# FP8 linear stage: output scaling of the previous pair of rows interleaved with the Vector engine's FP8 rounding steps

A Trainium2 kernel in raw Bass, reviewed for correctness before it was run.

## The reference

~~~python
import numpy as np
import jax
import jax.numpy as jnp
def _softmax(x, axis=-1):
    return jax.nn.softmax(x, axis=axis)
def _gelu(x):
    return jax.nn.gelu(x, approximate=True)
def _silu(x):
    return jax.nn.silu(x)
def _sigmoid(x):
    return jax.nn.sigmoid(x)
def _layernorm(x, axis=-1, eps=1e-05):
    m = jnp.mean(x, axis=axis, keepdims=True)
    v = jnp.var(x, axis=axis, keepdims=True)
    return (x - m) / jnp.sqrt(v + eps)
def _scatter_add(tgt, idx, src, axis=0):
    return tgt.at[idx].add(src)
def _segment_sum(src, seg, n):
    return jax.ops.segment_sum(src, seg, n)
kernel_name = 'mk_flamingo_gated_d2_seqx_r4_421506'
def setup_inputs(seed: int=0):
    np.random.seed(seed)
    _w = jnp.asarray
    def _rec_inputs():
        import jax
        import jax.numpy as jnp
        _rk = jax.random.key(seed)
        x = -0.0002928 + 1 * jax.random.normal(jax.random.fold_in(_rk, 1), (16, 128, 256), jnp.float32)
        _lenS = 128 - jax.random.randint(jax.random.fold_in(_rk, 7), (16,), 0, max(1, 128 // 4) + 1, jnp.int32)
        _lenS2 = 128 - jax.random.randint(jax.random.fold_in(_rk, 8), (16,), 0, max(1, 128 // 4) + 1, jnp.int32)
        _ctx_1024P = jax.random.normal(jax.random.fold_in(_rk, 11), (16, 16, 256), jnp.float32)
        _ctx_1024c = jax.random.dirichlet(jax.random.fold_in(_rk, 511), 0.3 * jnp.ones((16,), jnp.float32), (16, 128))
        _ctx_1024t = jnp.einsum('bsk,bkd->bsd', _ctx_1024c, _ctx_1024P)
        _ctx_1024t = _ctx_1024t * jax.lax.rsqrt(jnp.mean(jnp.square(_ctx_1024t)) + 1e-12) * 0.953939
        ctx_1024 = -1.39393e-06 + 0.999914 * (_ctx_1024t + 0.3 * jax.random.normal(jax.random.fold_in(_rk, 611), (16, 128, 256), jnp.float32))
        itok_BxSx2_0_63 = jax.random.randint(jax.random.fold_in(_rk, 12), (16, 128, 2), 0, 64, jnp.int32)
        _g = jax.random.normal(jax.random.fold_in(_rk, 9001), (2, 2), jnp.float32)
        _g = jnp.sign(_g) * jnp.maximum(jnp.abs(_g), 1.0) + (_g == 0) * 1.0
        g_xattn = _g[0]
        g_ffn = _g[1]
        return (x, ctx_1024, itok_BxSx2_0_63, g_xattn, g_ffn)
    x, ctx_1024, itok_BxSx2_0_63, g_xattn, g_ffn = _rec_inputs()
    def _L0_xattn_setup():
        import jax, jax.numpy as jnp
        import numpy as np
        ROPE_BASE = 100.0
        def _rope1d(tok, pos1d, base=ROPE_BASE):
            d = tok.shape[-1]
            inv_freq = 1.0 / base ** (jnp.arange(0, d, 2, dtype=jnp.float32) / d)
            ang = pos1d.astype(jnp.float32)[..., None] * inv_freq
            ang = jnp.concatenate([ang, ang], axis=-1)
            cos = jnp.cos(ang)[:, None]
            sin = jnp.sin(ang)[:, None]
            x1, x2 = jnp.split(tok, 2, axis=-1)
            rot = jnp.concatenate([-x2, x1], axis=-1)
            return tok * cos + rot * sin
        def _rope2d(tok, pos):
            ty, tx = jnp.split(tok, 2, axis=-1)
            ty = _rope1d(ty, pos[..., 0])
            tx = _rope1d(tx, pos[..., 1])
            return jnp.concatenate([ty, tx], axis=-1)
        key = jax.random.key(seed)
        ks = jax.random.split(key, 16)
        B, Nq, Nk, dim, H = (2, 512, 512, 256, 16)
        s = dim ** (-0.5)
        inp = {'query': jax.random.normal(ks[0], (B, Nq, dim), jnp.float32), 'key': jax.random.normal(ks[1], (B, Nk, dim), jnp.float32), 'value': jax.random.normal(ks[2], (B, Nk, dim), jnp.float32), 'Wq': jax.random.normal(ks[3], (dim, dim), jnp.float32) * s, 'bq': jnp.zeros((dim,), jnp.float32), 'Wk': jax.random.normal(ks[4], (dim, dim), jnp.float32) * s, 'bk': jnp.zeros((dim,), jnp.float32), 'Wv': jax.random.normal(ks[5], (dim, dim), jnp.float32) * s, 'bv': jnp.zeros((dim,), jnp.float32), 'Wp': jax.random.normal(ks[6], (dim, dim), jnp.float32) * s, 'bp': jnp.zeros((dim,), jnp.float32), 'qpos': jax.random.randint(ks[7], (B, Nq, 2), 0, 64, jnp.int64 if jax.config.jax_enable_x64 else jnp.int32), 'kpos': jax.random.randint(ks[8], (B, Nk, 2), 0, 64, jnp.int64 if jax.config.jax_enable_x64 else jnp.int32), 'num_cls': 1}
        return inp
    _L0_xattn_all = _L0_xattn_setup()
    _L0_xattn_in = {k: v for k, v in _L0_xattn_all.items() if k in ('Wq', 'bq', 'Wk', 'bk', 'Wv', 'bv', 'Wp', 'bp')}
    del _L0_xattn_all
    def _L0_ffn_setup():
        import jax, jax.numpy as jnp
        import numpy as np
        B, T, C, I, E = (4, 512, 256, 704, 7)
        def _swiglu(h, w1, w2, w3):
            return jax.nn.silu(h @ w1.T) * (h @ w3.T) @ w2.T
        key = jax.random.key(seed)
        ks = jax.random.split(key, 9)
        sc_c = 1.0 / np.sqrt(C)
        sc_i = 1.0 / np.sqrt(I)
        return {'x': jax.random.normal(ks[0], (B, T, C), jnp.float32), 'router_w': jax.random.normal(ks[1], (E, C), jnp.float32) * sc_c, 'routing_bias': jnp.zeros((E,), jnp.float32), 'sw1': jax.random.normal(ks[2], (I, C), jnp.float32) * sc_c, 'sw2': jax.random.normal(ks[3], (C, I), jnp.float32) * sc_i, 'sw3': jax.random.normal(ks[4], (I, C), jnp.float32) * sc_c, 'ew1': jax.random.normal(ks[5], (E, I, C), jnp.float32) * sc_c, 'ew2': jax.random.normal(ks[6], (E, C, I), jnp.float32) * sc_i, 'ew3': jax.random.normal(ks[7], (E, I, C), jnp.float32) * sc_c}
    _L0_ffn_all = _L0_ffn_setup()
    _L0_ffn_in = {k: v for k, v in _L0_ffn_all.items() if k in ('router_w', 'routing_bias', 'sw1', 'sw2', 'sw3', 'ew1', 'ew2', 'ew3')}
    del _L0_ffn_all
    def _L1_xattn_setup():
        import jax, jax.numpy as jnp
        import numpy as np
        EPS = 1e-05
        def layer_norm(x, g, b):
            mu = jnp.mean(x, axis=-1, keepdims=True)
            var = jnp.var(x, axis=-1, keepdims=True)
            return (x - mu) * jax.lax.rsqrt(var + EPS) * g + b
        key = jax.random.key(seed)
        ks = jax.random.split(key, 8)
        dim, heads, dim_head = (256, 16, 64)
        inner = heads * dim_head
        b, n, m = (8, 1024, 64)
        s = dim ** (-0.5)
        return {'x': jax.random.normal(ks[0], (b, n, dim), jnp.float32), 'latents': jax.random.normal(ks[1], (b, m, dim), jnp.float32), 'ln_m_g': jnp.ones((dim,), jnp.float32), 'ln_m_b': jnp.zeros((dim,), jnp.float32), 'ln_l_g': jnp.ones((dim,), jnp.float32), 'ln_l_b': jnp.zeros((dim,), jnp.float32), 'Wq': jax.random.normal(ks[2], (dim, inner), jnp.float32) * s, 'Wkv': jax.random.normal(ks[3], (dim, 2 * inner), jnp.float32) * s, 'Wout': jax.random.normal(ks[4], (inner, dim), jnp.float32) * s}
    _L1_xattn_all = _L1_xattn_setup()
    _L1_xattn_in = {k: v for k, v in _L1_xattn_all.items() if k in ('ln_m_g', 'ln_m_b', 'ln_l_g', 'ln_l_b', 'Wq', 'Wkv', 'Wout')}
    del _L1_xattn_all
    def _L1_ffn_setup():
        import jax, jax.numpy as jnp
        import numpy as np
        FP8_MAX = 448.0
        def quant_fp8(x):
            amax = jnp.max(jnp.abs(x)).astype(jnp.float32)
            scale = jnp.minimum(FP8_MAX / jnp.maximum(amax, 1e-12), FP8_MAX)
            x_fp8 = jnp.clip(x * scale, -FP8_MAX, FP8_MAX).astype(jnp.float8_e4m3fn)
            return (x_fp8, 1.0 / scale)
        key = jax.random.key(seed)
        k1, k2, k3 = jax.random.split(key, 3)
        B, S, IN, OUT = (4, 2048, 256, 256)
        input = jax.random.normal(k1, (B, S, IN), dtype=jnp.float32)
        bound = 1.0 / np.sqrt(IN)
        weight = jax.random.uniform(k2, (OUT, IN), dtype=jnp.float32, minval=-bound, maxval=bound)
        bias = jax.random.uniform(k3, (OUT,), dtype=jnp.float32, minval=-bound, maxval=bound)
        return {'input': input, 'weight': weight, 'bias': bias}
    _L1_ffn_all = _L1_ffn_setup()
    _L1_ffn_in = {k: v for k, v in _L1_ffn_all.items() if k in ('weight', 'bias')}
    del _L1_ffn_all
    return {'x': x, 'ctx_1024': ctx_1024, 'itok_BxSx2_0_63': itok_BxSx2_0_63, 'g_xattn': g_xattn, 'g_ffn': g_ffn, 'L0_xattn_Wq': _L0_xattn_in['Wq'], 'L0_xattn_bq': _L0_xattn_in['bq'], 'L0_xattn_Wk': _L0_xattn_in['Wk'], 'L0_xattn_bk': _L0_xattn_in['bk'], 'L0_xattn_Wv': _L0_xattn_in['Wv'], 'L0_xattn_bv': _L0_xattn_in['bv'], 'L0_xattn_Wp': _L0_xattn_in['Wp'], 'L0_xattn_bp': _L0_xattn_in['bp'], 'L0_ffn_router_w': _L0_ffn_in['router_w'], 'L0_ffn_routing_bias': _L0_ffn_in['routing_bias'], 'L0_ffn_sw1': _L0_ffn_in['sw1'], 'L0_ffn_sw2': _L0_ffn_in['sw2'], 'L0_ffn_sw3': _L0_ffn_in['sw3'], 'L0_ffn_ew1': _L0_ffn_in['ew1'], 'L0_ffn_ew2': _L0_ffn_in['ew2'], 'L0_ffn_ew3': _L0_ffn_in['ew3'], 'L1_xattn_ln_m_g': _L1_xattn_in['ln_m_g'], 'L1_xattn_ln_m_b': _L1_xattn_in['ln_m_b'], 'L1_xattn_ln_l_g': _L1_xattn_in['ln_l_g'], 'L1_xattn_ln_l_b': _L1_xattn_in['ln_l_b'], 'L1_xattn_Wq': _L1_xattn_in['Wq'], 'L1_xattn_Wkv': _L1_xattn_in['Wkv'], 'L1_xattn_Wout': _L1_xattn_in['Wout'], 'L1_ffn_weight': _L1_ffn_in['weight'], 'L1_ffn_bias': _L1_ffn_in['bias']}
def reference(x, ctx_1024, itok_BxSx2_0_63, g_xattn, g_ffn, L0_xattn_Wq, L0_xattn_bq, L0_xattn_Wk, L0_xattn_bk, L0_xattn_Wv, L0_xattn_bv, L0_xattn_Wp, L0_xattn_bp, L0_ffn_router_w, L0_ffn_routing_bias, L0_ffn_sw1, L0_ffn_sw2, L0_ffn_sw3, L0_ffn_ew1, L0_ffn_ew2, L0_ffn_ew3, L1_xattn_ln_m_g, L1_xattn_ln_m_b, L1_xattn_ln_l_g, L1_xattn_ln_l_b, L1_xattn_Wq, L1_xattn_Wkv, L1_xattn_Wout, L1_ffn_weight, L1_ffn_bias):
    import jax
    import jax.numpy as jnp
    def _L0_xattn_ref(query, key, value, Wq, bq, Wk, bk, Wv, bv, Wp, bp, qpos, kpos, num_cls):
        import jax, jax.numpy as jnp
        import numpy as np
        ROPE_BASE = 100.0
        def _rope1d(tok, pos1d, base=ROPE_BASE):
            d = tok.shape[-1]
            inv_freq = 1.0 / base ** (jnp.arange(0, d, 2, dtype=jnp.float32) / d)
            ang = pos1d.astype(jnp.float32)[..., None] * inv_freq
            ang = jnp.concatenate([ang, ang], axis=-1)
            cos = jnp.cos(ang)[:, None]
            sin = jnp.sin(ang)[:, None]
            x1, x2 = jnp.split(tok, 2, axis=-1)
            rot = jnp.concatenate([-x2, x1], axis=-1)
            return tok * cos + rot * sin
        def _rope2d(tok, pos):
            ty, tx = jnp.split(tok, 2, axis=-1)
            ty = _rope1d(ty, pos[..., 0])
            tx = _rope1d(tx, pos[..., 1])
            return jnp.concatenate([ty, tx], axis=-1)
        B, Nq, C = query.shape
        Nk = key.shape[1]
        H = 16
        Dh = C // H
        scale = Dh ** (-0.5)
        nc = int(num_cls)
        def split_heads(x, W, b, N):
            return (x @ W.T + b).reshape(B, N, H, Dh).transpose(0, 2, 1, 3)
        q = split_heads(query, Wq, bq, Nq)
        k = split_heads(key, Wk, bk, Nk)
        v = split_heads(value, Wv, bv, Nk)
        q_nc = _rope2d(q[:, :, nc:], qpos[:, nc:])
        k_nc = _rope2d(k[:, :, nc:], kpos[:, nc:])
        sim_rope = jnp.einsum('bhqd,bhkd->bhqk', q_nc, k_nc)
        if nc > 0:
            sim_qcls_k = jnp.einsum('bhqd,bhkd->bhqk', q[:, :, :nc], k[:, :, nc:])
            sim_q = jnp.einsum('bhqd,bhkd->bhqk', q, k[:, :, :nc])
            sim = jnp.concatenate([sim_qcls_k, sim_rope], axis=-2)
            sim = jnp.concatenate([sim_q, sim], axis=-1)
        else:
            sim = sim_rope
        attn = jax.nn.softmax(sim * scale, axis=-1)
        x = jnp.einsum('bhqk,bhkd->bhqd', attn, v)
        x = x.transpose(0, 2, 1, 3).reshape(B, Nq, C)
        return x @ Wp.T + bp
    def _L0_ffn_ref(x, router_w, routing_bias, sw1, sw2, sw3, ew1, ew2, ew3):
        import jax, jax.numpy as jnp
        import numpy as np
        B, T, C, I, E = (4, 512, 256, 704, 7)
        def _swiglu(h, w1, w2, w3):
            return jax.nn.silu(h @ w1.T) * (h @ w3.T) @ w2.T
        b, t, c = x.shape
        shared_out = _swiglu(x, sw1, sw2, sw3)
        logits = jnp.clip(x @ router_w.T + routing_bias, -50.0, 50.0)
        probs = jax.nn.sigmoid(logits)
        num_switched = 1
        topk_probs, topk_idx = jax.lax.top_k(probs, num_switched)
        topk_probs = jnp.clip(topk_probs, 1e-08, 1.0 - 1e-08)
        xf = x.reshape(-1, c)
        sel = topk_idx.reshape(-1)
        p = topk_probs.reshape(-1)
        switched = jnp.zeros_like(xf)
        n_experts = ew1.shape[0]
        for e in range(n_experts):
            y = _swiglu(xf, ew1[e], ew2[e], ew3[e])
            w = jnp.where(sel == e, p, 0.0)
            switched = switched + w[:, None] * y
        switched = switched.reshape(b, t, c)
        total_weight = 0.5 + topk_probs.sum(axis=-1)
        total_weight = jnp.clip(total_weight[..., None] + 1e-08, 0.5, 2.0)
        return 0.5 / total_weight * shared_out + switched / total_weight
    def _L1_xattn_ref(x, latents, ln_m_g, ln_m_b, ln_l_g, ln_l_b, Wq, Wkv, Wout):
        import jax, jax.numpy as jnp
        import numpy as np
        EPS = 1e-05
        def layer_norm(x, g, b):
            mu = jnp.mean(x, axis=-1, keepdims=True)
            var = jnp.var(x, axis=-1, keepdims=True)
            return (x - mu) * jax.lax.rsqrt(var + EPS) * g + b
        heads, dim_head = (16, 64)
        scale = dim_head ** (-0.5)
        x = layer_norm(x, ln_m_g, ln_m_b)
        lat = layer_norm(latents, ln_l_g, ln_l_b)
        b, m, _ = lat.shape
        q = lat @ Wq
        kv_input = jnp.concatenate([x, lat], axis=1)
        kv = kv_input @ Wkv
        k, v = jnp.split(kv, 2, axis=-1)
        def split_heads(t):
            return t.reshape(t.shape[0], t.shape[1], heads, dim_head).transpose(0, 2, 1, 3)
        q, k, v = (split_heads(q), split_heads(k), split_heads(v))
        dots = jnp.einsum('bhid,bhjd->bhij', q, k) * scale
        attn = jax.nn.softmax(dots, axis=-1)
        out = jnp.einsum('bhij,bhjd->bhid', attn, v)
        out = out.transpose(0, 2, 1, 3).reshape(b, m, heads * dim_head)
        return out @ Wout
    def _L1_ffn_ref(input, weight, bias):
        import jax, jax.numpy as jnp
        import numpy as np
        FP8_MAX = 448.0
        def quant_fp8(x):
            amax = jnp.max(jnp.abs(x)).astype(jnp.float32)
            scale = jnp.minimum(FP8_MAX / jnp.maximum(amax, 1e-12), FP8_MAX)
            x_fp8 = jnp.clip(x * scale, -FP8_MAX, FP8_MAX).astype(jnp.float8_e4m3fn)
            return (x_fp8, 1.0 / scale)
        prev_shape = input.shape
        x2d = input.reshape(-1, weight.shape[1])
        w_fp8, w_scale = quant_fp8(weight)
        x_fp8, x_scale = quant_fp8(x2d)
        acc = jnp.matmul(x_fp8.astype(jnp.float32), w_fp8.astype(jnp.float32).T)
        out2d = (acc * (x_scale * w_scale) + bias).astype(jnp.bfloat16)
        out = out2d.reshape(*prev_shape[:-1], weight.shape[0]).astype(input.dtype)
        return out
    x = x + jnp.tanh(g_xattn[0]) * _L0_xattn_ref(_layernorm(x, axis=-1), ctx_1024, ctx_1024, L0_xattn_Wq, L0_xattn_bq, L0_xattn_Wk, L0_xattn_bk, L0_xattn_Wv, L0_xattn_bv, L0_xattn_Wp, L0_xattn_bp, itok_BxSx2_0_63, itok_BxSx2_0_63, 1)
    x = x + jnp.tanh(g_ffn[0]) * _L0_ffn_ref(_layernorm(x, axis=-1), L0_ffn_router_w, L0_ffn_routing_bias, L0_ffn_sw1, L0_ffn_sw2, L0_ffn_sw3, L0_ffn_ew1, L0_ffn_ew2, L0_ffn_ew3)
    x = x + jnp.tanh(g_xattn[1]) * _L1_xattn_ref(ctx_1024, _layernorm(x, axis=-1), L1_xattn_ln_m_g, L1_xattn_ln_m_b, L1_xattn_ln_l_g, L1_xattn_ln_l_b, L1_xattn_Wq, L1_xattn_Wkv, L1_xattn_Wout)
    x = x + jnp.tanh(g_ffn[1]) * _L1_ffn_ref(_layernorm(x, axis=-1), L1_ffn_weight, L1_ffn_bias)
    return x
_drawn_inputs = setup_inputs
def setup_inputs(seed=0):
    import zlib
    import numpy as np
    out = dict(_drawn_inputs(seed))
    spreads = {'g_ffn': (-1.0, 0.59),
     'L0_xattn_bq': (0.0, 0.1),
     'L0_xattn_bk': (0.0, 0.353),
     'L0_xattn_bv': (0.0, 0.1),
     'L0_xattn_bp': (0.0, 0.1),
     'L0_ffn_routing_bias': (0.0, 0.1),
     'L1_xattn_ln_m_g': (1.0, 0.2),
     'L1_xattn_ln_m_b': (0.0, 0.1),
     'L1_xattn_ln_l_g': (1.0, 0.2),
     'L1_xattn_ln_l_b': (0.0, 0.1)}
    factors = {}
    for name, (base, spread) in spreads.items():
        noise = np.random.default_rng([zlib.crc32(name.encode()), seed]).standard_normal(out[name].shape)
        drawn = base * np.exp(spread * noise) if base else spread * noise
        out[name] = jnp.asarray(drawn.astype(out[name].dtype))
    for name, factor in factors.items():
        out[name] = (out[name] * factor).astype(out[name].dtype)
    return out
~~~

## The kernel before

This version passed the check below.

Parts that the change does not touch are left out, as marked.

~~~python
from contextlib import ExitStack
import numpy as np
import concourse.bass as bass
from concourse import mybir
F32 = mybir.dt.float32
BF16 = mybir.dt.bfloat16
I32 = mybir.dt.int32
U32 = mybir.dt.uint32
ALU = mybir.AluOpType
ACT = mybir.ActivationFunctionType
AX = mybir.AxisListType
P = 128
NB = 16
D = 256
KT = D // P
EPS = 1e-5
H0, DH0 = 16, 16
SLOT = 64
KSTACK = 3 * DH0
ROPE_BASE = 100.0
NFREQ = DH0 // 4
ANGLE_STEPS = 11 + NFREQ
NE = 7
FF = 704
FT = -(-FF // P)
FLAST = FF - (FT - 1) * P
W1, W3, W2 = 0, KT * FF, 2 * KT * FF
WCOLS = W2 + FT * D
QC = WCOLS // 4
NTOK = NB * P
NT = (NTOK + NE * (P - 1)) // P
CH = 512
NCH = NTOK // CH
H1, DH1 = 16, 64
SIGMOID_ONE = 25 * float(np.log(2))
# ... lines 36 to 50 left out
def stage_rope_attention(nc, T, C, tag="A"):
    xres = C["xres"]
    with ExitStack() as ctx:
        def sb(name, shape, dt=F32):
            return ctx.enter_context(nc.sbuf_tensor(tag + name, shape, dt))
        def ps(name, shape, dt=F32):
            return ctx.enter_context(nc.psum_tensor(tag + name, shape, dt))
        def sem(name):
            return nc.alloc_semaphore(name=tag + name)
# ... lines 60 to 73 left out
        E = sb("E", [P, H0, P])
        PT = sb("PT", [P, H0, P])
# ... lines 76 to 78 left out
        OT = sb("OT", [P, KT, P])
# ... lines 80 to 149 left out
        def halves(ap):
            return ap.rearrange("p h (a s f) -> p h a s f", a=2, s=2)
        def table(tab, b, half=None):
            if half is None:
                t = tab[:, bass.ds(b, 1), :, :, :].rearrange("p o a s f -> p o (a s f)")
# ... lines 155 to 157 left out
        with nc.Block() as block:
# ... lines 159 to 179 left out
            def _(pool):
# ... lines 181 to 183 left out
                pool.wait_ge(C["s_tanh"], 1)
                pool.tensor_scalar(bias[:, 3, :], bias[:, 3, :], tg[:, 0:1], None, ALU.mult).then_inc(s_bpg, 1)
                pool.wait_ge(s_bpg, 1)
                stats_gpsimd(pool)
                pool.wait_ge(s_tabs, 3)
                def rope_k(b, u):
# ... lines 190 to 193 left out
                    for s in range(2):
                        pool.tensor_tensor(halves(krot[:])[:, :, :, s, :], halves(kb)[:, :, :, 1 - s, :],
                                           table(sinT, b, s), ALU.mult).then_inc(s_krot, 1)
                    pool.tensor_scalar(k3[:, :, DH0:2 * DH0], kb, first[:], None, ALU.mult).then_inc(s_k3, 1)
                    pool.tensor_scalar(k3[:, :, 2 * DH0:3 * DH0], kb, rest[:], None, ALU.mult).then_inc(s_k3, 1)
                    pool.wait_ge(s_kcos, b + 1)
                    pool.wait_ge(s_krot, 2 * b + 2)
# ... lines 201 to 208 left out
            def _(act):
                act.wait_ge(s_tab, ANGLE_STEPS)
                act.activation(sc[:, 0], red[:, 0], ACT.Sin).then_inc(s_sin, 1)
                act.activation(sc[:, 1], red[:, 2], ACT.Sin).then_inc(s_sin, 1)
                def begin(b, u):
                    act.wait_ge(s_xTp, b + 1)
                    wait(act, s_qp, b - 1)
                    act.activation(xnT[:, u], pT[0][:, 0:KT], ACT.Copy).then_inc(s_xT, 1)
                def turn(b, u, which):
                    wait(act, s_S, 4 * b - 4)
                    dst, first_bank, src, done = {"q": (qT, 0, s_qTp, s_qT), "k": (kT, 2, s_kTp, s_kT)}[which]
                    for h in range(2):
                        act.wait_ge(src, 2 * b + h + 1)
                        act.activation(dst[:, u, 4 * h:4 * h + 4], pS[first_bank + h][:], ACT.Copy).then_inc(done, 1)
                def exp(b, j):
                    act.wait_ge(s_sub, 4 * b + j + 1)
                    act.activation(E[:, 4 * j:4 * j + 4], E[:, 4 * j:4 * j + 4], ACT.Exp,
                                   scale=DH0 ** -0.5).then_inc(s_E, 1)
                def evac(b, j):
                    act.wait_ge(s_PTp, 4 * b + j + 1)
# ... lines 229 to 257 left out
            def _(pe):
# ... lines 259 to 289 left out
                def turn(b, u, which):
                    src, first_bank, ready, done = {"q": (q3, 0, s_q3, s_qTp), "k": (k3, 2, s_k3, s_kTp)}[which]
                    pe.wait_ge(ready, 3 * (b + 1))
                    wait(pe, s_sub, 4 * b - 2 + first_bank)
                    for h in range(2):
                        for n in range(4):
                            mm = pe.transpose(pS[first_bank + h][:, n],
                                              src[:, 8 * h + 2 * n:8 * h + 2 * n + 2].rearrange("p h d -> p (h d)"),
                                              ident[:])
                        mm.then_inc(done, 1)
                def weigh(b, u, begun):
                    for j in range(4):
# ... lines 302 to 304 left out
                        elif j == 1:
                            pe.wait_ge(s_xT, begun)
                        else:
                            pe.wait_ge(s_PT, 4 * b + j - 1)
                        for n in range(4):
# ... lines 310 to 350 left out
            def _(dve):
# ... lines 352 to 358 left out
                for f in range(NFREQ):
                    inv = np.float32(1.0) / np.float32(ROPE_BASE) ** np.float32(2 * f / (DH0 // 2))
                    ins = dve.tensor_scalar(ang[:, :, :, f], posf[:], float(inv), None, ALU.mult)
                    n_tab[0] += 1
                    ins.then_inc(s_tab, 1)
                dve.wait_ge(s_tab, n_tab[0])
                MAGIC = 1.5 * 2.0 ** 23
                TWO_PI = 2 * np.pi
# ... lines 367 to 370 left out
                link(dve.tensor_scalar(turns[:], ang[:], float(1 / TWO_PI), MAGIC, ALU.mult, ALU.add))
                link(dve.tensor_scalar(turns[:], turns[:], -MAGIC, None, ALU.add))
                for c in (c1, c2, c3):
                    link(dve.scalar_tensor_tensor(ang[:], turns[:], -c, ang[:], ALU.mult, ALU.add))
                PI = float(np.nextafter(np.float32(np.pi), np.float32(0)))
                link(dve.tensor_scalar(red[:, 0], ang[:], PI, -PI, ALU.min, ALU.max))
                link(dve.tensor_scalar(red[:, 2], ang[:], float(np.pi / 2), None, ALU.add))
                link(dve.tensor_scalar(red[:, 1], red[:, 2], float(np.pi), -TWO_PI, ALU.is_gt, ALU.mult))
                link(dve.tensor_tensor(red[:, 2], red[:, 2], red[:, 1], ALU.add))
# ... lines 380 to 383 left out
                for s in range(2):
                    ins = dve.tensor_scalar(cosT[:, :, :, s, :], sc[:, 1], rest[:], None, ALU.mult)
                    link(ins)
                    ins = dve.tensor_scalar(sinT[:, :, :, s, :], sc[:, 0], rest[:], -1.0 if s == 0 else 1.0,
                                            ALU.mult, ALU.mult)
                    link(ins)
# ... lines 390 to 404 left out
                def rope_q(b, u):
# ... lines 406 to 419 left out
                    for s in range(2):
                        dve.tensor_tensor(halves(qrot[:])[:, :, :, s, :], halves(qb)[:, :, :, 1 - s, :],
                                          table(sinT, b, s), ALU.mult).then_inc(s_qrot, 1)
                    dve.tensor_scalar(q3[:, :, 2 * DH0:3 * DH0], qb, first[:], None, ALU.mult).then_inc(s_q3, 1)
                    dve.wait_ge(s_qcos, b + 1)
                    dve.wait_ge(s_qrot, 2 * b + 2)
# ... lines 426 to 434 left out
                def finish(b):
# ... lines 436 to 447 left out
                    dve.bn_stats(stats[:], xw[:]).then_inc(s_bs, 1)
                    dve.tensor_scalar(x, xw[:], 0.0, None, ALU.add).then_inc(s_keep, 1)
                    dve.wait_ge(s_bs, b + 1)
                    dve.tensor_scalar(bstats[:, bass.ds(b, 1), :].rearrange("p o n -> p (o n)"), stats[:], 0.0, None,
                                      ALU.add).then_inc(s_keep, 1)
                def first_(b, u):
                    norm(0, 0)
                    rope_q(0, 0)
                    norm(1, 1)
                def step(b, u):
                    shift(b - 1)
                    rope_q(b, u)
                    if isinstance(b, int) and b == 1:
                        dve.wait_ge(s_cx, 16)
                    dve.bn_stats(ctx_stats[:, bass.ds(b, 1), :].rearrange("p o n -> p (o n)"), row(cx, b)).then_inc(s_cst, 1)
                    if ahead(b, NB):
                        norm(b + 1, 1 - u)
                    finish(b - 1)
                def last(b, u):
                    shift(b - 1)
                    dve.bn_stats(ctx_stats[:, 0], cx[:, 0]).then_inc(s_cst, 1)
                    dve.wait_ge(s_cst, NB)
                    for j in range(NB):
                        dve.bn_aggr(C["ctx_mv"][:, j], ctx_stats[:, j]).then_inc(s_cmv, 1)
                    finish(b - 1)
                rotate(dve, NB, first_, step, last)
def norm_stats(nc, C, tag):
    def sem(name):
        return nc.alloc_semaphore(name=tag + name)
    mv, rstd, half, vare, bstats = (C[k] for k in ("mv", "rstd", "half", "vare", "bstats"))
    s_mv, s_ve, s_rstd = sem("mean_var"), sem("var_eps"), sem("rstd_ready")
    def vector(dve):
        for b in range(NB):
            dve.bn_aggr(mv[:, b], bstats[:, b]).then_inc(s_mv, 1)
    def gpsimd(pool):
        pool.wait_ge(s_mv, NB)
        pool.tensor_scalar(vare[:], mv[:, :, 1], EPS, None, ALU.add).then_inc(s_ve, 1)
        pool.wait_ge(s_ve, 1)
        pool.tensor_tensor(rstd[:], vare[:], half[:], ALU.pow).then_inc(s_rstd, 1)
    return vector, gpsimd, s_rstd
FP8_MAX = 448.0
FP8_SCALE_STEPS = 4
FP8_STEPS = 4
def fp8_scale(dve, sc, greatest, steps):
    for i, make in enumerate((
            lambda: dve.tensor_scalar(sc[:, 1:2], greatest[:], 1e-12, None, ALU.max),
            lambda: dve.reciprocal(sc[:, 1:2], sc[:, 1:2]),
            lambda: dve.tensor_scalar(sc[:, 0:1], sc[:, 1:2], FP8_MAX, FP8_MAX, ALU.mult, ALU.min),
            lambda: dve.reciprocal(sc[:, 1:2], sc[:, 0:1]))):
        make().then_inc(steps, 1)
        dve.wait_ge(steps, i + 1)
def to_fp8(dve, dst, src, sc, place, steps, n, done):
    z, s = place
    dve.tensor_scalar(z, src, sc[:, 0:1], FP8_MAX, ALU.mult, ALU.min).then_inc(steps, 1)
    dve.wait_ge(steps, n + 1)
    dve.tensor_scalar(s.bitcast(U32), z.bitcast(U32), 0x7F800000, None, ALU.bitwise_and).then_inc(steps, 1)
    dve.wait_ge(steps, n + 2)
    dve.tensor_scalar(s, s, 2.0 ** -6, 1.5 * 2.0 ** 20, ALU.max, ALU.mult).then_inc(steps, 1)
    dve.wait_ge(steps, n + 3)
    dve.scalar_tensor_tensor(z, z, -FP8_MAX, s, ALU.max, ALU.add).then_inc(steps, 1)
    dve.wait_ge(steps, n + 4)
    dve.tensor_tensor(dst, z, s, ALU.subtract).then_inc(done, 1)
def row(ap, b):
    return ap[:, bass.ds(b, 1), :].rearrange("p o n -> p (o n)")
def stage_experts(nc, T, C, tag="B"):
    xres, ident, mv, rstd, tg = (C[k] for k in ("xres", "ident", "mv", "rstd", "tg"))
    with ExitStack() as ctx:
        def sb(name, shape, dt=F32):
            return ctx.enter_context(nc.sbuf_tensor(tag + name, shape, dt))
        def sem(name):
            return nc.alloc_semaphore(name=tag + name)
        we = sb("we", [P, 2, NE * WCOLS], BF16)
        ws = C["wide"][:, 0:2 * WCOLS].rearrange("p (a n) -> p a n", a=2)
        xT2 = C["wide"][:, 2 * WCOLS:2 * (WCOLS + KT * NTOK)].rearrange("p (a k t) -> p a k t", a=2, k=KT)
        stage = sb("stage", [P, 2, QC])
        cvar = sb("cvar", [P, NB])
        am = sb("am", [P, 1])
        amr = sb("amr", [P, 1])
        rw = sb("rw", [P, KT, NE])
        rb = sb("rb", [P, NE])
        spare = we[:, 0, (NE - 2) * WCOLS:(NE - 2) * WCOLS + 2 * NB * D].bitcast(F32).rearrange(
            "p (b n) -> p b n", n=D)
        lg = sb("lg", [P, NB, NE])
        key = sb("key", [P, NB, NE])
        pr = sb("pr", [P, NB, NE])
        one = sb("one", [P, NB, NE])
        run = sb("run", [P, NB + 1, NE])
        tmp = sb("tmp", [P, NB, NE])
        pos = sb("pos", [P, NB])
        posi = C["slot_of"]
        r16 = sb("r16", [P, NB])
        p16 = sb("p16", [P, NB])
        cshare = sb("cshare", [P, NB])
        croute = C["croute"]
        cnt = sb("cnt", [P, NE])
        cnti = sb("cnti", [P, NE], I32)
        ends = sb("ends", [P, NE + 1])
        pref_i = sb("pref_i", [P, NE], I32)
        pref = sb("pref", [P, NE])
        slot_i = sb("slot_i", [1, NT], I32)
        slot_f = sb("slot_f", [1, NT])
        past = sb("past", [1, NT, NE])
        eidf = sb("eidf", [1, NT])
        eid = sb("eid", [1, NT], I32)
        bank = [ctx.enter_context(nc.psum_tensor(f"{tag}bank{i}", [P, 512], F32)) for i in range(8)]
# ... lines 553 to 601 left out
        s_amr = sem("linear_weights_greatest_of_all")
        s_q = sem("linear_rounding_steps")
        s_wq = sem("linear_weights_rounded")
        stats_vector, stats_gpsimd, s_rstd = norm_stats(nc, C, tag)
        with nc.Block() as block, ExitStack() as rctx:
            below = rctx.enter_context(nc.sbuf_tensor(tag + "below", [P, P], F32))
            ones = rctx.enter_context(nc.sbuf_tensor(tag + "ones", [P, P], F32))
            xw = rctx.enter_context(nc.sbuf_tensor(tag + "xw", [P, 2, D], F32))
            xT = rctx.enter_context(nc.sbuf_tensor(tag + "xT", [P, 2, KT, P], F32))
# ... lines 611 to 621 left out
            def _(pool):
# ... lines 623 to 635 left out
                low(1)
                pool.tensor_scalar(cvar[:], C["ctx_mv"][:, :, 1], EPS, None, ALU.add).then_inc(s_cve, 1)
                pool.wait_ge(s_cve, 1)
                pool.tensor_tensor(C["ctx_rstd"][:], cvar[:], C["half"][:], ALU.pow).then_inc(s_crs, 1)
# ... lines 640 to 644 left out
            def _(act):
# ... lines 646 to 655 left out
                high(1)
                rotate(act, NB, evac, evac, lambda j, u: None)
                act.wait_ge(s_key, 1)
                act.activation(pr[:], pr[:], ACT.Exp, scale=-1.0).then_inc(s_ex, 1)
                high(2)
                high(3)
            @block.tensor
            def _(pe):
# ... lines 664 to 676 left out
                def step(j, u):
                    turn(j, u)
                    logits(j - 1, 1 - u)
                rotate(pe, NB, turn, step, lambda j, u: logits(j - 1, 1 - u))
                pe.wait_ge(s_k2, 1)
                pe.wait_ge(s_one, 1)
# ... lines 683 to 686 left out
            def _(dve):
# ... lines 688 to 707 left out
                def step(j, u):
                    norm(j, u)
                    low(j - 1, 1 - u)
                rotate(dve, NB, norm, step, lambda j, u: low(j - 1, 1 - u))
                dve.wait_ge(s_lgp, NB)
                dve.tensor_tensor(lg[:], bank[2][:, 0:NB * NE].rearrange("p (b e) -> p b e", b=NB),
# ... lines 714 to 726 left out
                dve.wait_ge(s_one, 1)
                link(dve.tensor_scalar(pr[:], pr[:], 1.0, None, ALU.add))
                link(dve.reciprocal(pr[:], pr[:]))
                link(dve.tensor_tensor(tmp[:], pr[:], one[:], ALU.mult))
# ... lines 731 to 736 left out
                link(dve.tensor_tensor(croute[:], r16[:], p16[:], ALU.mult))
                link(dve.tensor_scalar(croute[:], croute[:], tg[:, 2:3], None, ALU.mult))
                link(dve.memset(run[:, 0], 0.0))
                link(dve.memset(ends[:, 0:1], 0.0))
                dve.wait_ge(s_cum, 1)
                total = bank[5][:, 0:NB * NE].rearrange("p (b e) -> p b e", b=NB)
                for b in range(NB):
                    link(dve.tensor_tensor(run[:, b + 1], run[:, b], total[:, b], ALU.add))
                link(dve.tensor_scalar(cnti[:], run[:, NB], float(P - 1), None, ALU.add))
                link(dve.tensor_scalar(cnti[:], cnti[:], P.bit_length() - 1, None, ALU.logical_shift_right))
                link(dve.tensor_copy(cnt[:], cnti[:]))
                for e in range(NE):
                    link(dve.tensor_tensor(ends[:, e + 1:e + 2], ends[:, e:e + 1], cnt[:, e:e + 1], ALU.add))
                link(dve.tensor_scalar(cnt[:], ends[:, 0:NE], float(P), None, ALU.mult))
                early = bank[4][:, 0:NB * NE].rearrange("p (b e) -> p b e", b=NB)
                link(dve.tensor_tensor(tmp[:], run[:, 0:NB], early, ALU.add))
# ... lines 753 to 759 left out
                link(dve.tensor_reduce(eidf[:], past[:], AX.X, ALU.add))
                link(dve.tensor_scalar(eid[:], eidf[:], float(NE - 1), None, ALU.min))
        act_s = sb("act_s", [P, 2, CH])
        hid = sb("hid", [P, FT * P])
        h2 = sb("h2", [P, 2, 2, FT * P], BF16)
        ysb = sb("ysb", [P, 2, D])
        QLATE = 4 * (NE - 2)
        def quarters(c, m):
            extra = 2
            if isinstance(c, int) and c == 0:
                return (2 * m, 2 * m + 1) if m < extra else (m + extra,)
            if isinstance(c, int) and c == NCH - 1:
                q0 = FT * c + extra
                return (q0 + 2 * m, q0 + 2 * m + 1) if m < extra else (q0 + m + extra,)
            return (c * FT + (m + extra),)
        assert 4 * NE == NCH * FT + 4 and FT % 2 == 0 and FT * (NCH - 1) + 2 <= QLATE
        def quarter(part, q):
            return we[:, part, bass.ds(q * QC, QC)]
        with nc.Block() as block:
# ... lines 779 to 789 left out
            def _(pool):
                pool.wait_ge(C["s_zeroed"], 16 * NT)
                for j in range(NB):
                    pool.indirect_dma_start(
                        out=C["slots"].rearrange("t p n -> (t p) n"),
                        out_offset=bass.IndirectOffsetOnAxis(ap=posi[:, j:j + 1].bitcast(U32), axis=0),
                        in_=spare[:, j], in_offset=None).then_inc(s_scat, 16)
                pool.wait_ge(s_scat, 16 * NB)
                pool.memset(hid[:, FF:FT * P], 0.0).then_inc(s_pad, 1)
                for u in range(2):
                    pool.memset(ysb[:, u], 0.0).then_inc(s_yst[u], 16)
            def m_rows(m):
                return P if m < FT - 1 else FLAST
            def before(n, m):
                return n if m == 0 else n - 1
            def rounds(eng, body):
                body(0)
# ... lines 807 to 829 left out
            def _(pe):
                def hidden(c, m):
                    n, u, rows = c * FT + m, m % 2, m_rows(m)
                    for which, base, done in ((0, W1, s_h1), (1, W3, s_h3)):
# ... lines 834 to 838 left out
                        for k in range(KT):
                            cols = slice(base + k * FF + m * P, base + k * FF + (m + 1) * P)
                            for a, b in ((0, 0), (0, 1), (1, 0)):
                                mm = pe.matmul(bank[2 * which + u][:], ws[:, a, cols],
                                               xT2[:, b, k, bass.ds(c * CH, CH)], start=(i == 0), stop=(i == 5))
                                i += 1
                        mm.then_inc(done, 1)
                def result(c, m):
                    n, u, rows = c * FT + m, m % 2, m_rows(m)
# ... lines 848 to 891 left out
        HT_BANKS = ((0, 4 * P), (1, (FT - 4) * P))
        with nc.Block() as block:
# ... lines 894 to 913 left out
            HH = FF // 2
# ... lines 915 to 955 left out
            def _(pe):
# ... lines 957 to 965 left out
                def hidden(t, u):
                    e = expert(t)
                    pe.wait_ge(s_tl, t + 1)
                    for base, b0, done in ((W1, 1, s_e1), (W3, 3, s_e3)):
# ... lines 970 to 973 left out
                        for i in range(2):
                            for k in range(KT):
                                for a, b in ((0, 0), (0, 1), (1, 0)):
                                    mm = pe.matmul(bank[b0 + i][:, 0:HH], xh[:, u, b, k],
                                                   we[:, a, bass.ds(e * WCOLS + (base + k * FF + i * HH), HH)],
                                                   start=(k + a + b == 0), stop=(k == KT - 1 and a == 1))
                        mm.then_inc(done, 1)
                def turn_hidden(t, u):
                    pe.wait_ge(s_ed, t + 1)
# ... lines 983 to 1047 left out
def stage_resampler(nc, T, C, tag="C"):
    xres, ident, mv, rstd, tg, half = (C[k] for k in ("xres", "ident", "mv", "rstd", "tg", "half"))
    with ExitStack() as ctx:
        def sb(name, shape, dt=F32):
            return ctx.enter_context(nc.sbuf_tensor(tag + name, shape, dt))
        def sem(name):
            return nc.alloc_semaphore(name=tag + name)
        NK = 2 * P
        INNER = H1 * DH1
        G = 4
# ... lines 1058 to 1079 left out
        E = sb("E", [P, 2, 4, NK])
        PT = sb("PT", [P, 2, 4, 2, P])
# ... lines 1082 to 1084 left out
        OT = sb("OT", [P, 2, INNER // P, P], BF16)
        pS = [ctx.enter_context(nc.psum_tensor(f"{tag}pS{i}", [P, 4, NK], F32)) for i in range(2)]
        pF = ctx.enter_context(nc.psum_tensor(f"{tag}pF", [P, 512], F32))
        pT = [ctx.enter_context(nc.psum_tensor(f"{tag}pT{i}", [P, 4, P], F32)) for i in range(2)]
        pO = ctx.enter_context(nc.psum_tensor(f"{tag}pO", [P, 512], F32))
# ... lines 1090 to 1135 left out
        GC = 4
# ... lines 1137 to 1142 left out
        with nc.Block() as block:
# ... lines 1144 to 1158 left out
            def _(act):
# ... lines 1160 to 1166 left out
                def q(b, u, i):
                    act.wait_ge(s_qp, 2 * b + i + 1)
                    act.activation(qT[:, u, 4 * i:4 * i + 4].rearrange("p m t -> p (m t)"), pF[:], ACT.Copy
                                   ).then_inc(s_q, 1)
                def k(b, u, i):
                    act.wait_ge(s_kp, 4 * b + i + 1)
                    act.activation(kT[:, u, 2 * i:2 * i + 2].rearrange("p m t -> p (m t)"), pF[:], ACT.Copy
                                   ).then_inc(s_k, 1)
                def exp(b, u, g):
                    act.wait_ge(s_sub, 4 * b + g + 1)
                    act.activation(E[:, g % 2], E[:, g % 2], ACT.Exp, scale=DH1 ** -0.5).then_inc(s_E, 1)
                def turned(b, u, g):
                    if g >= 2:
# ... lines 1180 to 1225 left out
            def _(pe):
                pe.wait_ge(s_one, 1)
                def turn(b, u, i):
# ... lines 1229 to 1234 left out
                    mm.then_inc(s_Tp, 1)
                def product(out, lhs, rhs, done=None):
                    i = 0
                    for k in range(KT):
# ... lines 1239 to 1242 left out
                def q(b, u, i):
# ... lines 1244 to 1247 left out
                    else:
                        pe.wait_ge(s_q, 2 * b + 1)
                    for m in range(4 * i, 4 * i + 4):
                        mm = product(pF[:, m % 4 * P:(m % 4 + 1) * P], lambda a, k: wq[:, a, k, m * P:(m + 1) * P],
                                     lambda c, k: kv2[:, u, c, k, P:NK])
                    mm.then_inc(s_qp, 1)
                def k_(b, u, i):
                    if isinstance(b, int) and b == 0:
                        pe.wait_ge(s_lo, 2)
                    if i == 0:
                        pe.wait_ge(s_q, 2 * b + 2)
                    else:
                        pe.wait_ge(s_k, 4 * b + i)
                    for m in range(2 * i, 2 * i + 2):
                        mm = product(pF[:, m % 2 * NK:(m % 2 + 1) * NK],
                                     lambda a, k: wk[:, a, k, m * P:(m + 1) * P], lambda c, k: kv2[:, u, c, k])
                    mm.then_inc(s_kp, 1)
                def v(b, u, i):
                    if isinstance(b, int) and b == 0:
                        pe.wait_ge(s_lo, 3)
                    if i == 0:
                        pe.wait_ge(s_k, 4 * b + 4)
                        wait(pe, s_OTl, 2 * b - 1)
                    else:
                        pe.wait_ge(s_v, 4 * b + i)
                    t, h = i // 2, i % 2
                    product(pF[:], lambda a, k: kv2[:, u, a, k, t * P:(t + 1) * P],
                            lambda c, k: wv[:, c, k, h * 512:(h + 1) * 512]).then_inc(s_vp, 1)
                def scores(b, u, g):
                    if g == 0:
                        pe.wait_ge(s_q, 2 * b + 2)
                        pe.wait_ge(s_k, 4 * b + 4)
                    if g >= 2:
# ... lines 1281 to 1299 left out
                def weigh(b, u, g):
                    pe.wait_ge(s_PT, 8 * b + 2 * g + 2)
                    if g == 0:
                        pe.wait_ge(s_v, 4 * b + 4)
                        wait(pe, s_x, b)
                    else:
                        pe.wait_ge(s_On, 4 * b + g)
                    for r in range(2):
# ... lines 1308 to 1336 left out
            def _(dve):
# ... lines 1338 to 1351 left out
                def norm(b, u, i):
                    for src, ap, means, scales in ((0, cx, mvctx, rctx), (1, xres, mv, rlat)):
                        m = means[:, bass.ds(b, 1), 0:1].rearrange("p o n -> p (o n)")
                        dve.tensor_scalar(xc[:, src], row(ap, b), m, scales[:, bass.ds(b, 1)],
                                          ALU.subtract, ALU.mult).then_inc(s_xc, 1)
                def scale(b, u, i):
                    dve.wait_ge(s_Tp, b + 1)
                    wait(dve, s_kvh, b)
                    wait(dve, s_kvl, b)
                    for src in range(2):
                        for k in range(KT):
                            dve.tensor_scalar(kvf[:, k, src * P:(src + 1) * P],
                                              pF[:, (2 * k + src) * P:(2 * k + src + 1) * P],
                                              gb[:, src, 0, k:k + 1], gb[:, src, 1, k:k + 1],
                                              ALU.mult, ALU.add).then_inc(s_aff, 1)
                    dve.wait_ge(s_kvh, b + 1)
# ... lines 1368 to 1380 left out
                def shift(b, u, g):
                    dve.wait_ge(s_S, 4 * b + g + 1)
                    if g >= 2:
                        dve.wait_ge(s_sub, 4 * b + g - 1)
                    else:
                        wait(dve, s_x, b)
                    dve.tensor_reduce(mx[:, g % 2], pS[g % 2][:], AX.X, ALU.max).then_inc(s_mx, 1)
# ... lines 1388 to 1392 left out
                def o_norm(b, u, g):
                    dve.wait_ge(s_O, 4 * b + g + 1)
                    if g >= 1:
                        dve.wait_ge(s_On, 4 * b + g)
                    else:
                        wait(dve, s_x, b)
                    if g % 2 == 0:
                        wait(dve, s_OTp, 2 * b + g // 2 - 1 if g else 2 * b)
                    dve.reciprocal(rs[:], psO[:, :, DH1]).then_inc(s_rs, 1)
                    dve.wait_ge(s_rs, 4 * b + g + 1)
# ... lines 1403 to 1420 left out
                def add(b, u, i):
# ... lines 1422 to 1430 left out
                    dve.wait_ge(s_bs, b + 1)
                    dve.tensor_scalar(row(xres, b), xw[:], 0.0, None, ALU.add).then_inc(s_keep, 1)
                    dve.bn_aggr(mv1[:], stats[:]).then_inc(s_mv1, 1)
                    if not isinstance(b, int) or b >= 1:
# ... lines 1435 to 1441 left out
                norm(0, 0, 0)
                interleaved(dve, {"T": scale, "norm": norm_next, "v": v},
                            {"exp": shift, "PV": o_norm, "OT": o_low, "y": add})
                norm_new(NB - 1)
                dve.wait_ge(s_xr, NB)
                greatest(NB - 1)
ORDER = [("F", "T", 0), ("A", "S", 0), ("A", "S", 1), ("F", "q", 0), ("A", "exp", 0), ("F", "q", 1),
# ... lines 1449 to 1453 left out
def stage_linear(nc, T, C, out, tag="D"):
    xres, tg, ident, rows, wq = (C[k] for k in ("xres", "tg", "ident", "rows", "linear_wq"))
    with ExitStack() as ctx:
        def sb(name, shape, dt=F32):
            return ctx.enter_context(nc.sbuf_tensor(tag + name, shape, dt))
        def sem(name):
            return nc.alloc_semaphore(name=tag + name)
        GB = 2
        bias = sb("bias", [P, D])
        xq = sb("xq", [P, NB, D], BF16)
        place = sb("place", [P, 2, 2, GB * D])
        am = sb("am", [P, 1])
        amr = sb("amr", [P, 1])
        sc = sb("sc", [P, 2])
        back = sb("back", [P, 1])
        idb = sb("idb", [P, P], BF16)
# ... lines 1470 to 1474 left out
        pT = [ctx.enter_context(nc.psum_tensor(f"{tag}pT{i}", [P, KT, P], BF16)) for i in range(2)]
        pY = [ctx.enter_context(nc.psum_tensor(f"{tag}pY{i}", [P, 512], F32)) for i in range(2)]
        s_in = sem("bias_in")
        s_id = sem("identity")
        s_am = sem("greatest_of_partition")
        s_amr = sem("greatest")
        s_c = sem("scale_steps")
        s_back = sem("output_scale")
        s_q = sem("rounding_steps")
        s_xq = sem("x_rounded")
        s_Tp = sem("xT_in_psum")
        s_T = sem("xT")
# ... lines 1487 to 1492 left out
        with nc.Block() as block:
            @block.sync
            def _(sp):
                sp.dma_start(bias[:], T["D_bias"].partition_broadcast(P)).then_inc(s_in, 16)
                for b in range(NB):
                    sp.wait_ge(s_fin, b + 1)
# ... lines 1499 to 1513 left out
            def _(act):
                def gate(b):
                    u = b % 2
                    act.wait_ge(s_yf, b + 1)
                    act.activation(yb[:, u], yf[:, u], ACT.Copy).then_inc(s_yb, 1)
                    act.wait_ge(s_yb, b + 1)
                    if b >= 2:
                        act.wait_ge(s_fin, b - 1)
                    act.activation(yg[:, u], yb[:, u], ACT.Copy, scale=tg[:, 3:4]).then_inc(s_yg, 1)
                for b in range(NB):
                    u = b % 2
                    act.wait_ge(s_Tp, b + 1)
                    if b >= 2:
                        act.wait_ge(s_y, b - 1)
                    act.activation(xT[:, u], pT[u][:], ACT.Copy).then_inc(s_T, 1)
                    if b >= 1:
                        gate(b - 1)
                gate(NB - 1)
            @block.tensor
            def _(pe):
                pe.wait_ge(s_id, 1)
                def turn(b):
                    u = b % 2
                    pe.wait_ge(s_xq, b // GB + 1)
                    if b >= 2:
                        pe.wait_ge(s_T, b - 1)
                    for k in range(KT):
                        mm = pe.transpose(pT[u][:, k], xq[:, b, k * P:(k + 1) * P], idb[:])
                    mm.then_inc(s_Tp, 1)
                turn(0)
                for b in range(NB):
                    u = b % 2
                    if b + 1 < NB:
                        turn(b + 1)
                    pe.wait_ge(s_T, b + 1)
                    if b >= 2:
                        pe.wait_ge(s_yf, b - 1)
                    for k in range(KT):
                        mm = pe.matmul(pY[u][:, 0:D], xT[:, u, k], wq[:, k], start=(k == 0), stop=(k == KT - 1))
                    mm.then_inc(s_y, 1)
            @block.vector
            def _(dve):
                dve.tensor_reduce(am[:], C["greatest"][:], AX.X, ALU.max).then_inc(s_am, 1)
                dve.wait_ge(s_amr, 1)
                fp8_scale(dve, sc, amr, s_c)
                dve.tensor_tensor(back[:], sc[:, 1:2], C["linear_sc"][:, 1:2], ALU.mult).then_inc(s_back, 1)
                def scale(b):
                    u = b % 2
                    dve.wait_ge(s_y, b + 1)
                    if b >= 2:
                        dve.wait_ge(s_yb, b - 1)
                    dve.scalar_tensor_tensor(yf[:, u], pY[u][:, 0:D], back[:], bias[:], ALU.mult,
                                             ALU.add).then_inc(s_yf, 1)
                for r in range(NB // GB):
                    if r >= 2:
                        dve.wait_ge(s_xq, r - 1)
                    cols = slice(GB * r, GB * (r + 1))
                    to_fp8(dve, xq[:, cols].rearrange("p b n -> p (b n)"), rows[:, cols].rearrange("p b n -> p (b n)"),
                           sc, (place[:, r % 2, 0], place[:, r % 2, 1]), s_q, FP8_STEPS * r, s_xq)
                    if r == 1:
                        dve.wait_ge(s_in, 16)
                        dve.wait_ge(s_back, 1)
                    if r >= 1:
                        for b in range(GB * (r - 1), GB * r):
                            scale(b)
                for b in range(NB - GB, NB):
                    scale(b)
def build(nc, T, out):
    with ExitStack() as ctx:
        def sb(name, shape, dt=F32):
            return ctx.enter_context(nc.sbuf_tensor(name, shape, dt))
        def sem(name):
            return ctx.enter_context(nc.semaphore(name))
        C = {}
        C["xres"] = xres = sb("xres", [P, NB, D])
        C["ident"] = ident = sb("ident", [P, P])
        C["first"] = first = sb("first", [P, 1])
        C["rest"] = rest = sb("rest", [P, 1])
        C["mv"] = mv = sb("mv", [P, NB, 2])
        C["rstd"] = rstd = sb("rstd", [P, NB])
        C["tg"] = tg = sb("tg", [P, 4])
        C["half"] = half = sb("half", [P, NB])
        C["vare"] = vare = sb("vare", [P, NB])
        C["bstats"] = stats0 = sb("bstats", [P, NB, 6])
        C["s_ident"] = s_ident = sem("ident_ready")
        C["s_masks"] = s_masks = sem("masks_ready")
        C["s_tanh"] = s_tanh = sem("tanh_ready")
        C["ctx_mv"] = sb("ctx_mv", [P, NB, 2])
        C["ctx_rstd"] = sb("ctx_rstd", [P, NB])
        C["pos"] = sb("pos", [P, NB, 2], I32)
        C["zero"] = sb("zero", [P, D])
        C["eps"] = sb("eps", [P, 1])
        C["wide"] = sb("wide", [P, 2 * max(WCOLS + KT * NTOK, 4 * KT * H1 * DH1)], BF16)
        C["slot_of"] = sb("slot_of", [P, NB], I32)
        C["croute"] = sb("croute", [P, NB])
        C["linear_w"] = sb("linear_w", [P, KT, D])
        C["linear_wq"] = sb("linear_wq", [P, KT, D], BF16)
        C["linear_sc"] = sb("linear_sc", [P, 2])
        C["s_pos"] = sem("pos_in")
        C["s_zero"] = sem("zeros_made")
        C["s_zeroed"] = sem("slots_zeroed")
        C["s_wide"] = sem("resampler_weights_in")
        C["slots"] = nc.dram_tensor(
            "slots", (NT, P, D), F32, kind="Internal").ap()
        C["results"] = nc.dram_tensor("results", (NT, P, D), F32, kind="Internal").ap()
        C["s_x"] = s_x = [sem(f"x_in{q}") for q in range(4)]
        s_g = sem("gates_in")
        s_m = sem("setup_memsets")
        with nc.Block() as block:
            @block.sync
# ... lines 1624 to 1656 left out
def kernel(**inputs):
# ... lines 1658 to 1696 left out
    T = {n: nc.dram_tensor(f"in_{n}", v.shape, mybir.dt.from_np(v.dtype), kind="ExternalInput").ap()
         for n, v in arrays.items()}
    out = nc.dram_tensor("out", (P, NB, D), F32, kind="ExternalOutput").ap()
# ... lines 1700 to 1703 left out
~~~

## The change

Each FP8 rounding round on the Vector engine is a chain of dependent instructions with a semaphore wait between them, so the engine idles while each step drains. The change gives `to_fp8` a `between` callback and uses it in `stage_linear` to run the two `scale(b)` instructions of the previous round in the first two gaps. The one-time waits for the bias and the output scale move into `scale(0)`. The arithmetic and the other callers of `to_fp8` are meant to stay as they were.

~~~diff
--- before.py
+++ after.py
@@ -495,13 +495,15 @@
             lambda: dve.tensor_scalar(sc[:, 0:1], sc[:, 1:2], FP8_MAX, FP8_MAX, ALU.mult, ALU.min),
             lambda: dve.reciprocal(sc[:, 1:2], sc[:, 0:1]))):
         make().then_inc(steps, 1)
         dve.wait_ge(steps, i + 1)
-def to_fp8(dve, dst, src, sc, place, steps, n, done):
+def to_fp8(dve, dst, src, sc, place, steps, n, done, between=lambda i: None):
     z, s = place
     dve.tensor_scalar(z, src, sc[:, 0:1], FP8_MAX, ALU.mult, ALU.min).then_inc(steps, 1)
+    between(0)
     dve.wait_ge(steps, n + 1)
     dve.tensor_scalar(s.bitcast(U32), z.bitcast(U32), 0x7F800000, None, ALU.bitwise_and).then_inc(steps, 1)
+    between(1)
     dve.wait_ge(steps, n + 2)
     dve.tensor_scalar(s, s, 2.0 ** -6, 1.5 * 2.0 ** 20, ALU.max, ALU.mult).then_inc(steps, 1)
     dve.wait_ge(steps, n + 3)
     dve.scalar_tensor_tensor(z, z, -FP8_MAX, s, ALU.max, ALU.add).then_inc(steps, 1)
@@ -1558,8 +1560,11 @@
                 fp8_scale(dve, sc, amr, s_c)
                 dve.tensor_tensor(back[:], sc[:, 1:2], C["linear_sc"][:, 1:2], ALU.mult).then_inc(s_back, 1)
                 def scale(b):
                     u = b % 2
+                    if b == 0:
+                        dve.wait_ge(s_in, 16)
+                        dve.wait_ge(s_back, 1)
                     dve.wait_ge(s_y, b + 1)
                     if b >= 2:
                         dve.wait_ge(s_yb, b - 1)
                     dve.scalar_tensor_tensor(yf[:, u], pY[u][:, 0:D], back[:], bias[:], ALU.mult,
@@ -1568,15 +1573,10 @@
                     if r >= 2:
                         dve.wait_ge(s_xq, r - 1)
                     cols = slice(GB * r, GB * (r + 1))
                     to_fp8(dve, xq[:, cols].rearrange("p b n -> p (b n)"), rows[:, cols].rearrange("p b n -> p (b n)"),
-                           sc, (place[:, r % 2, 0], place[:, r % 2, 1]), s_q, FP8_STEPS * r, s_xq)
-                    if r == 1:
-                        dve.wait_ge(s_in, 16)
-                        dve.wait_ge(s_back, 1)
-                    if r >= 1:
-                        for b in range(GB * (r - 1), GB * r):
-                            scale(b)
+                           sc, (place[:, r % 2, 0], place[:, r % 2, 1]), s_q, FP8_STEPS * r, s_xq,
+                           between=lambda i: scale(GB * (r - 1) + i) if r >= 1 else None)
                 for b in range(NB - GB, NB):
                     scale(b)
 def build(nc, T, out):
     with ExitStack() as ctx:
~~~

## The check

The check is the build for the chip, then a run in the instruction-level simulator with its race detector on. The run must end, and the outputs must be finite and agree with the reference within bounds. The ways it can end:

A. it passes
B. a data race: two accesses to the same memory (SBUF, PSUM or DRAM) that nothing orders, a PSUM bank conflict among them
C. a semaphore race: a wait that different increments can meet, or an increment or clear that is not ordered with a wait and can change what the wait sees
D. deadlock or hang: instructions wait on each other for ever, whether the build finds the cycle, the simulator stops, or the run times out
E. NaN or inf turns up in an output or on the way
F. wrong values: finite, but they differ from the reference by more than the check allows
G. a read of memory that was never written or still holds another tile's data, or an access out of bounds
H. the build refuses the kernel: no space, an operand or instruction that the hardware rules do not allow, or a check of the builder such as low-precision accumulation
I. the chip stops the program with an error

## The review, before the run

The change moves instructions within one engine's stream, so the main risk is a wait placed ahead of the increment it depends on.

**Vector stream, `stage_linear`.** `GB = 2` and `NB = 16`, so there are 8 rounds.
- Before the change, round r issued all five steps of `to_fp8`, ending in `dve.tensor_tensor(dst, z, s, ALU.subtract).then_inc(done, 1)`, which raises `s_xq` to r+1. Only then did it call `scale(2r-2)` and `scale(2r-1)`.
- Now `between(0)` calls `scale(2r-2)` after the first step and `between(1)` calls `scale(2r-1)` after the second. Both come before the `s_xq` increment of round r.

**Tensor stream.** It runs one turn ahead. For each b it issues `turn(b + 1)`, then waits on `s_T`, multiplies and increments `s_y`. `turn` opens with `pe.wait_ge(s_xq, b // GB + 1)`.
- b=0: `turn(1)` needs `s_xq >= 1`, which round 0 supplies. Matmul 0 then takes `s_y` to 1.
- b=1: `turn(2)` needs `s_xq >= 2//2+1 = 2`, which is the end of round 1. Matmul 1, which takes `s_y` to 2, stands after it.

**Round 1 on Vector, with numbers.**
- Step 0 issues. `scale(0)` waits for `s_in >= 16`, `s_back >= 1` and `s_y >= 1`, and all three arrive.
- The mask step issues. `scale(1)` then executes `dve.wait_ge(s_y, b + 1)`, that is `s_y >= 2`.
- `s_y` is 1. Its next increment is on matmul 1, behind `turn(2)`, which waits for `s_xq >= 2`.
- `s_xq` is 1. Its next increment is on the last step of round 1, behind `scale(1)`.

This is a cycle of two engines. No other instruction shown increments `s_y` or `s_xq`, and the whole Tensor body of this stage is visible. Engine streams do not step over a wait. The Trainium skill's page "TensorE: Matmul & The Clock Gate" allows only weight loads to be pulled ahead, with matmuls kept in program order, so matmul 1 cannot pass `turn(2)`.

ScalarE does not break the cycle. It copies `xT` for blocks 0 and 1 and runs `gate(0)`, then stops at `act.wait_ge(s_Tp, 3)`. Sync waits on `s_fin` for rows that never come.

The old order had no such cycle: `s_xq` reached 2 before `scale(1)` waited. The first callback alone would be safe, since matmul 2r-2 needs only `turn(2r-1)`, whose rows belong to round r-1. The second callback needs `turn(2r)`, whose rows belong to the current round.

**Checked and found safe.**
- `to_fp8` callers elsewhere get the default `between=lambda i: None`, so their streams are unchanged.
- The lambda reads `r`, but it is called inside the same trip, so late binding does no harm. For r = 0 it returns None.
- `s_q` counts: four increments per round against `FP8_STEPS * r`. `scale` increments only `s_yf`, so the waits still match.
- `place[:, r % 2]` is reused after `dve.wait_ge(s_xq, r - 1)`, as before.
- `yf[:, u]` is still guarded by `s_yb >= b-1`, and `pY[u]` by `s_yf >= b-1` on Tensor.
- `bias` and `back` are first read in `scale(0)`, after the moved waits.
- Shapes, dtypes and the FP8 arithmetic are unchanged, and there is no new buffer, so nothing here gives the build or the numerics a new reason to fail.

The place that deserves the least trust is `between(1)` in round 1 against `turn(b + 1)` on Tensor.

Chances: A 2%, B 1%, C 1%, D 94%, E 0.3%, F 0.7%, G 0.3%, H 0.5%, I 0.2%.

Forecast: D

## The result

The version deadlocked.

~~~text
DeadlockException: Deadlock detected!
simulate(): machine quiescent with 11 timeline(s) still parked — deadlock:
  core 0 I-8201: parked on SemWait { wait: SyncWait { sync_type: semaphore, id: 127, ant_name: Some("Dout_ready"), wait_mode: sem_ge_imm, wait_value: Some(2), wait_reg: None }, receive_overhead_ns: 0 }
  core 0 I-8240: parked on SemWait { wait: SyncWait { sync_type: semaphore, id: 126, ant_name: Some("Dy_gated"), wait_mode: sem_ge_imm, wait_value: Some(2), wait_reg: None }, receive_overhead_ns: 35 }
  core 0 I-8242: parked on DeviceAcquire { device: Engine { engine: Pool, component: WAIT_STAGE }, role: OTHER, parts: DeviceParts { mask: 65535, mode: 0 } }
  core 0 I-8294: parked on SemWait { wait: SyncWait { sync_type: semaphore, id: 121, ant_name: Some("DxT_in_psum"), wait_mode: sem_ge_imm, wait_value: Some(3), wait_reg: None }, receive_overhead_ns: 4 }
  core 0 I-8422: parked on SemWait { wait: SyncWait { sync_type: semaphore, id: 120, ant_name: Some("Dx_rounded"), wait_mode: sem_ge_imm, wait_value: Some(2), wait_reg: None }, receive_overhead_ns: 12 }
  core 0 I-8566: parked on SemWait { wait: SyncWait { sync_type: semaphore, id: 123, ant_name: Some("Dy_in_psum"), wait_mode: sem_ge_imm, wait_value: Some(2), wait_reg: None }, receive_overhead_ns: 7 }
  core 0 I-8568: parked on DeviceAcquire { device: Engine { engine: DVE, component: WAIT_STAGE }, role: OTHER, parts: DeviceParts { mask: 65535, mode: 0 } }
  core 0 I-8570: parked on DeviceAcquire { device: Engine { engine: DVE, component: WAIT_STAGE }, role: OTHER, parts: DeviceParts { mask: 65535, mode: 0 } }
  core 0 I-8572: parked on DeviceAcquire { device: Engine { engine: DVE, component: WAIT_STAGE }, role: OTHER, parts: DeviceParts { mask: 65535, mode: 0 } }
  core 0 I-8574: parked on DeviceAcquire { device: Engine { engine: DVE, component: WAIT_STAGE }, role: OTHER, parts: DeviceParts { mask: 65535, mode: 0 } }
  core 0 I-8576: parked on DeviceAcquire { device: Engine { engine: DVE, component: WAIT_STAGE }, role: OTHER, parts: DeviceParts { mask: 65535, mode: 0 } }
  Core 0: PE waits for DVE, DVE waits for PE.
  The program has branches, so an instruction said to be still to come may never run.
  Core 0: PE is stuck at I-8422 (EventSemaphore, just before kernel.py:1543): Dx_rounded (Sem120) is 1 and must be >= 2. DVE I-8572 (TensorTensor, kernel.py:511) would add 1, but comes 3 instructions after I-8566, where DVE is stuck; 6 more instructions would add to it.
[cut]
~~~

## The repair

A later version passed the same check. Against the failing version:

~~~diff
--- before.py
+++ after.py
@@ -1569,20 +1569,20 @@
                         dve.wait_ge(s_yb, b - 1)
                     dve.scalar_tensor_tensor(yf[:, u], pY[u][:, 0:D], back[:], bias[:], ALU.mult,
                                              ALU.add).then_inc(s_yf, 1)
                 for r in range(NB // GB):
                     if r >= 2:
                         dve.wait_ge(s_xq, r - 1)
                     cols = slice(GB * r, GB * (r + 1))
                     to_fp8(dve, xq[:, cols].rearrange("p b n -> p (b n)"), rows[:, cols].rearrange("p b n -> p (b n)"),
                            sc, (place[:, r % 2, 0], place[:, r % 2, 1]), s_q, FP8_STEPS * r, s_xq,
-                           between=lambda i: scale(GB * (r - 1) + i) if r >= 1 else None)
-                for b in range(NB - GB, NB):
+                           between=lambda i: scale(GB * r - 3 + i) if GB * r - 3 + i >= 0 else None)
+                for b in range(NB - 3, NB):
                     scale(b)
 def build(nc, T, out):
     with ExitStack() as ctx:
         def sb(name, shape, dt=F32):
             return ctx.enter_context(nc.sbuf_tensor(name, shape, dt))
         def sem(name):
             return ctx.enter_context(nc.semaphore(name))
         C = {}
         C["xres"] = xres = sb("xres", [P, NB, D])
~~~

## Why

**The lines.** In the changed Vector stream, round r of `to_fp8`, from r = 1 on, calls `scale(GB * (r - 1) + i)` from `between(0)` and `between(1)`. With `GB = 2` these are `scale(2r-2)` and `scale(2r-1)`. Both now stand before the round's last step, `dve.tensor_tensor(dst, z, s, ALU.subtract).then_inc(done, 1)`, which is the only place in the round that raises `s_xq`.

**Code order on Tensor.** For b = 1 the loop body issues `turn(b + 1)`, that is `turn(2)`, and after it the matmul whose `mm.then_inc(s_y, 1)` takes `s_y` to 2. `turn(2)` opens with `pe.wait_ge(s_xq, b // GB + 1)`, and 2 // 2 + 1 = 2.

**Code order on Vector, round 1.** First comes the clamp step, then `scale(0)`, then the mask step. Next is `scale(1)` with `dve.wait_ge(s_y, b + 1)`, that is `s_y >= 2`. The three remaining steps follow, and the last of them takes `s_xq` to 2.

**Events.**
- Round 0 brings `s_xq` to 1. Tensor passes `turn(0)` and `turn(1)`, and matmul 0 brings `s_y` to 1. `scale(0)` passes.
- Vector then stops at `scale(1)`, needing matmul 1. Matmul 1 stands behind `turn(2)`.
- Tensor stops at `turn(2)`, needing round 1's last step. That step stands behind `scale(1)`.

**The tool's message.** The tool reports "Dx_rounded (Sem120) is 1 and must be >= 2". The increment "comes 3 instructions after I-8566, where DVE is stuck", which matches the three rounding steps left after `scale(1)`. The "6 more instructions" that would add to it are the last steps of rounds 2 to 7. Vector itself is parked on `Dy_in_psum` with wait value 2. The wait for `DxT_in_psum` at 3 is ScalarE's third trip, held up by the missing `turn(2)`. The waits on `Dout_ready` and `Dy_gated` at 2 fit consumers of row 1, starved by the same stop.

**The repair.** `scale(GB * r - 3 + i)` makes each call scale one row earlier than before, so round r now runs `scale(2r-3)` and `scale(2r-2)`, where these rows exist.
- `scale(b)` needs matmul b, and so `turn(b + 1)`, and so `s_xq >= (b + 1) // 2 + 1`. For b = 2r-3 and for b = 2r-2 this is r, which the end of round r-1 has already supplied. The cycle is gone in every round, and the version passed the same check. This is a cure.
- The guard `GB * r - 3 + i >= 0` is needed because with the old guard `r >= 1` round 1 would call `scale(-1)`.
- `range(NB - 3, NB)` is needed because round 7 now ends at `scale(12)`. The old range would leave out row 13 (not run).

**What has nothing to do with it.** The `between` hook itself and the `s_in` and `s_back` waits moved into `scale(0)` remain in the passing version.

**Not settled.** No run shows whether the interleaving saves time. A version that interleaves only the first callback and issues the other row after `to_fp8` also breaks the cycle by the same count (not run).

## On a chip

The same cycle should hang a chip, because it lies in the order of the two instruction streams and their semaphore waits and not in any rule of the checker; the run would be expected to end in an execution timeout. This rests on the code and on the Trainium skill's "Debugging Trainium Hangs", which names an unsatisfiable set of semaphore waits as a usual cause of a kernel hang. No chip run is shown.

## The review in hindsight

The review was right, in letter and in cause. The deciding step was to look at what Tensor must issue before the matmul that `scale(1)` waits for, rather than only at the rows that matmul uses. Matmul 1 reads a row of round 0, so the data alone looks ready. It is the lookahead `turn(b + 1)`, placed ahead of it in the stream, that asks for `s_xq >= 2`.

Putting real values to `s_y` and `s_xq` in round 1 gave the two stuck waits that the tool later printed, and the predicted ScalarE stop at `act.wait_ge(s_Tp, 3)` also appears in the list. The remark that the first callback alone is safe holds as well: the repair keeps `scale(2r-2)` inside round r and moves `scale(2r-1)` out to the next round. No real flaw shows.

## What to carry to other kernels

When an instruction with a wait is moved earlier in an engine's stream, list the increments it now stands in front of, and check whether the engine it waits for needs any of them first. Count the other engine's lookahead too: a wait for item b may need whatever that engine issues for item b + 1 before it. Work the first trip where the two meet with real semaphore values, since a shift of a single row can decide between a cycle and a working overlap.
